# A change to a kernel

A Trainium2 kernel in raw Bass. Each change is traced through the code before it is run; then its result is given, and at the end why.

## The inputs

From the reference program:

~~~python
kernel_name = 'mk_adaln_ffn_d1_seqx_r4_e95f4a'
_drawn_inputs = setup_inputs
def setup_inputs(seed: int=0):
    np.random.seed(seed)
    _w = jnp.asarray
    def _rec_inputs():
        import jax
        import jax.numpy as jnp
        _rk = jax.random.key(seed)
        x = -7.109e-05 + 0.9999 * jax.random.normal(jax.random.fold_in(_rk, 1), (64, 64, 1024), jnp.float32)
        _lenS = 64 - jax.random.randint(jax.random.fold_in(_rk, 7), (64,), 0, max(1, 64 // 4) + 1, jnp.int32)
        _lenS2 = 64 - jax.random.randint(jax.random.fold_in(_rk, 8), (64,), 0, max(1, 64 // 4) + 1, jnp.int32)
        itok_B_0_15 = jax.random.randint(jax.random.fold_in(_rk, 11), (64,), 0, 16, jnp.int32)
        return (x, itok_B_0_15)
    x, itok_B_0_15 = _rec_inputs()
    def _L0_cond_setup():
        import jax, jax.numpy as jnp
        import numpy as np
        B, C, T = (64, 64, 1024)
        S, D = (16, 64)
        key = jax.random.key(seed)
        k1, k2, k3 = jax.random.split(key, 3)
        x = jax.random.normal(k1, (B, C, T), dtype=jnp.float32)
        condition = jax.random.randint(k2, (B,), 0, S, dtype=jnp.int64)
        bound = float(np.sqrt(6.0 / C))
        weights = jax.random.uniform(k3, (S, C, D), dtype=jnp.float32, minval=-bound, maxval=bound)
        return {'x': x, 'condition': condition, 'weights': weights}
    _L0_cond_all = _L0_cond_setup()
    _L0_cond_in = {k: v for k, v in _L0_cond_all.items() if k in ('weights',)}
    del _L0_cond_all
    def _L0_ffn_setup():
        import jax, jax.numpy as jnp
        import numpy as np
        BATCH, SEQ, D = (2, 512, 1024)
        K, TOPK, RANK = (64, 16, 16)
        ALPHA = 32.0
        SCALING = ALPHA / RANK
        key = jax.random.key(seed)
        k1, k2, k3, k4 = jax.random.split(key, 4)
        x = jax.random.normal(k1, (BATCH, SEQ, D), dtype=jnp.float32)
        A = jax.random.normal(k2, (K, RANK, D), dtype=jnp.float32) * 0.02
        B = jax.random.normal(k3, (K, D, RANK), dtype=jnp.float32) * 0.02
        Wr = jax.random.normal(k4, (K, D), dtype=jnp.float32) * 0.02
        return {'x': x, 'A': A, 'B': B, 'Wr': Wr}
    _L0_ffn_all = _L0_ffn_setup()
    _L0_ffn_in = {k: v for k, v in _L0_ffn_all.items() if k in ('A', 'B', 'Wr')}
    del _L0_ffn_all
    return {'x': x, 'itok_B_0_15': itok_B_0_15, 'L0_cond_weights': _L0_cond_in['weights'], 'L0_ffn_A': _L0_ffn_in['A'], 'L0_ffn_B': _L0_ffn_in['B'], 'L0_ffn_Wr': _L0_ffn_in['Wr']}
def setup_inputs(seed=0):
    import zlib
    import numpy as np
    out = dict(_drawn_inputs(seed))
    spreads = {}
    factors = {}
    for name, (base, spread) in spreads.items():
        noise = np.random.default_rng([zlib.crc32(name.encode()), seed]).standard_normal(out[name].shape)
        drawn = base * np.exp(spread * noise) if base else spread * noise
        out[name] = jnp.asarray(drawn.astype(out[name].dtype))
    for name, factor in factors.items():
        out[name] = (out[name] * factor).astype(out[name].dtype)
    return out
~~~

## The kernel

This version passes the check below. Parts that the changes do not touch are left out, as marked.

~~~python
from collections import deque
from contextlib import ExitStack
import concourse.bass as bass
from concourse import mybir
F32 = mybir.dt.float32
F32R = mybir.dt.float32r
I32 = mybir.dt.int32
ALU = mybir.AluOpType
AXIS = mybir.AxisListType
ACT = mybir.ActivationFunctionType
NS = 4
# ... lines 12 to 21 stand in the diff
USES2 = ["G12", "G11", "S2", "S3", "G22", "S1", "S4"]
CHAIN = {"P5", "P3", "P7", "P4", "Q6", "Q7", "Q4", "Q3"}
INTO = {"Q2": (4, 0), "Q1": (4, 0), "Q6": (4, 1), "Q7": (0, 1), "Q4": (0, 0), "Q5": (0, 1), "Q3": (4, 1)}
# ... lines 25 to 32 stand in the diff
         4: ((4, 1), (5, 1)), 5: ((6, 1), (7, 1))}
COND0_ORDER = [t for step in range(6) for t in COND0[step]]
# ... lines 35 to 41 stand in the diff
    if m == 1:
        return [("T1", c) for c in LATE[j]]
# ... lines 44 to 49 left out
        return [("T3", c) for c in (((0, 1), (2, 3), (), ()) if s == 0 else EARLY)[j]]
    if m == 5:
# ... lines 52 to 63 stand in the diff
    at, before, holder, nth = {}, {}, {}, {}
    def take(name, s, c):
        k = spare.popleft()
        at[name, s, c], before[name, s, c], holder[k] = k, holder.get(k), (name, s, c)
        nth[name, s, c] = len(nth) + 1
    def give(name, s):
        spare.extend(at[name, s, c] for c in range(4))
    for c in range(4):
        take("y21", 0, c)
    for s in range(NS):
# ... lines 74 to 85 left out
        for m in range(7):
# ... lines 87 to 94 stand in the diff
            spare.extend(range(NO, NO + 4))
    last = {k: [key for key, place in at.items() if place == k and key[1] == 0][-1] for k in (NO + 4, NO + 5)}
    return at, before, nth, last
AT, BEFORE, NTH, LAST_XO = places()
def tile_done(s, m, j):
# ... lines 100 to 124 stand in the diff
    return 5 + COND0_ORDER.index((i, a))
def rows_all(s, r, a):
    return 4 if (s, r, a) == (0, 0, 1) else rows_number(s, 4 * r + 3, a)
# ... lines 128 to 134 stand in the diff
        def sb(name, shape, dt):
# ... lines 136 to 138 left out
        def sem(name):
            return ctx.enter_context(nc.semaphore(name))
        R = sb("R", [128, 2, 8, 512], F32)
        Cq = sb("Cq", [128, 4, 4, 512], F32)
        Op = sb("Op", [128, NO, 2, 512], F32R)
        Wt = sb("Wt", [128, NW, 2, 512], F32R)
        Q = sb("Q", [128, 8, 1024], F32)
        u = sb("u", [128, 4, 512], F32)
        with nc.sbuf_tensor("BR", [128, 3, 4, 512], F32) as BR:
# ... lines 148 to 150 left out
        with nc.sbuf_tensor("xc", [128, 2, 1024], F32) as xc:
# ... lines 152 to 167 left out
        Pb = pb("Pb", [128, 4, 512])
# ... lines 169 to 171 left out
        p_first, p_second, p_cond, p_two = sem("p_first"), sem("p_second"), sem("p_cond"), sem("p_two")
# ... lines 173 to 175 left out
        a_s, a_sc, a_exp, a_sg, a_wr = sem("a_s"), sem("a_sc"), sem("a_exp"), sem("a_sg"), sem("a_wr")
        v_lo = {name: sem(f"v_lo_{name}") for name in [*USES1, "y12", *USES2]}
        v_wlo = sem("v_wlo")
        v_prod = {name: sem(f"v_{name}") for name in ("P1", "P6", "P7", "P4")}
        v_t1, v_t2, v_t3, v_t4 = sem("v_t1"), sem("v_t2"), sem("v_t3"), sem("v_t4")
        v_asum = sem("v_asum")
# ... lines 182 to 189 stand in the diff
        l_x0 = [[sem(f"l_x0{i}{a}") for a in range(2)] for i in range(8)]
        l_x1 = [sem(f"l_x1{n}") for n in range(4)]
        l_an = [[sem(f"l_an{i}{t}") for t in range(2)] for i in range(8)]
        l_b = [sem(f"l_b{i}") for i in range(4)]
        l_xc = [sem(f"l_xc{i}") for i in range(2)]
        l_w = [sem(f"l_w{i}") for i in range(8)]
        l_q = [sem(f"l_q{i}") for i in range(8)]
        o_q = [sem(f"o_q{i}") for i in range(8)]
# ... lines 198 to 204 stand in the diff
        Wa = xc[:, 0, :].rearrange("p (v d) -> p v d", d=64)
# ... lines 206 to 209 left out
        def s2_place(s, c):
# ... lines 211 to 238 stand in the diff
            return y(k, c, c + 1)[:, 0, :]
        def unit_source(n):
            m, j = n // 4, n % 4
            if m < 7:
                return (Q[:, j, 512:1024], Q[:, j, 0:512], Cq[:, 2, j, :], Q[:, j, 512:1024], Q[:, j, 0:512],
                        Q[:, j + 4, 0:512], Q[:, j + 4, 512:1024])[m]
            return (u[:, j, :], BR[:, 0, j, :], BR[:, 0, j, :], BR[:, 1, j, :], u[:, j, :], BR[:, 0, j, :],
                    BR[:, 2, j, :])[m - 7]
        def w_landed(n):
# ... lines 248 to 255 stand in the diff
            if name == "y12":
# ... lines 257 to 274 stand in the diff
        def x0_load(e, i, a):
# ... lines 276 to 285 left out
        def _(e):
            which_regs = [e.alloc_register(f"w{b}") for b in range(8)]
            loaded = [UNITS]
            def weights_load(used):
                while loaded[0] < BASE[NS] and loaded[0] - NW < used:
                    n = loaded[0]
                    k, had = n % NW, n - NW
# ... lines 293 to 308 stand in the diff
                for b in range(8):
                    i, h = 4 * half + b // 2, b % 2
                    e.wait_ge(p_cond, rows_number(s - 1, i, 0 if s > 1 or i < 4 else 1))
# ... lines 312 to 314 left out
            def x_load(s, i):
                k, n = i % 2, 8 * s + i
                if i >= 2:
                    e.wait_ge(p_cond, rows_number(s, i - 2, 0))
# ... lines 319 to 325 stand in the diff
            def q_load(s, i):
                n = 8 * s + i
                e.dma_start(Q[:, i, :], xf[128 * n:128 * n + 128, :]).then_inc(l_q[i], 16)
# ... lines 329 to 354 left out
            for s in range(NS):
                more = s + 1 < NS
                for m in range(7):
# ... lines 358 to 367 stand in the diff
                            e.dma_start(raws[q].rearrange("p a b -> p (a b)"),
                                        B[(1, 1, 0, 0)[q], (0, 1, 1, 0)[q]]).then_inc(l_b[q], 16)
                        if s and 8 <= step < 16:
                            if step < 12:
                                e.wait_ge(o_q[step - 8], 16 * s)
# ... lines 373 to 386 left out
                        if more and step in (24, 26):
                            x_load(s + 1, (step - 24) // 2)
                        if s == 0:
                            unit_store(4 + step)
# ... lines 391 to 404 stand in the diff
                                row = 128 * (8 * s + 4 + 2 * n)
                                e.dma_start(of[row:row + 256, lo:hi].rearrange("(i p) n -> p i n", p=128),
                                            Q[:, 4 + 2 * n:6 + 2 * n, lo:hi]).then_inc(o_two[n], 16)
                        elif name in ("Q1", "Q5", "Q3"):
                            e.wait_ge(v_out, out_done(s, m, i))
# ... lines 410 to 419 left out
        def _(e):
# ... lines 421 to 460 left out
            def second(s, m, i):
# ... lines 462 to 471 stand in the diff
                            e.wait_ge(v_wlo, n + 1)
                    for a, z in ((0, 0), (0, 1), (1, 0)):
                        t = e.matmul(Pb[:, i, :], part((USES2[m], s, c), a)[:, 128 * i:128 * i + 128], Wt[:, k, z, :],
                                     start=fresh and (c, a, z) == (0, 0, 0), stop=(c, a) == (3, 1),
# ... lines 476 to 496 stand in the diff
                t.then_inc(p_two, 1)
            def score(name, s, a, begin):
                for c in range(4):
                    e.wait_ge(v_lo[name], 4 * s + c + 1)
# ... lines 501 to 517 left out
            for s in range(NS):
                more = s + 1 < NS
# ... lines 520 to 561 left out
                                cond_half(0, x0[i], i, a)
# ... lines 563 to 574 stand in the diff
                                cond_half(s + 1, xc[:, k % 2, :], k, a)
        @block.scalar
        def _(e):
            def place_free(key):
                if BEFORE[key]:
                    e.wait_ge(*operand_used(*BEFORE[key]))
                elif AT[key] == NO + 4:
                    e.wait_ge(v_wbd, 16)
                elif NO <= AT[key] < NO + 4:
# ... lines 584 to 598 stand in the diff
                    e.wait_ge(o_t[n % NW], 16 * (n // NW))
                e.copy(Wt[:, n % NW, 0, :], unit_source(n)).then_inc(a_whi, 1)
            def cond_copy(s, i, a):
                v = rows_number(s, i, a)
                e.wait_ge(p_cond, v)
# ... lines 604 to 628 left out
            def hi_second(name, s, c):
# ... lines 630 to 632 left out
                elif name == "G11":
                    e.wait_ge(v_gate[3], 4 * s + c + 1)
                elif name == "S2":
# ... lines 636 to 651 stand in the diff
            x1_load(e, 3)
            e.dma_start(Q[64:128, 0, 512:1024], A[0, 64:128, 512:1024]).then_inc(l_an[0][1], 16)
# ... lines 654 to 682 left out
            for s in range(NS):
                more = s + 1 < NS
                for m, name in enumerate(FIRST):
                    for j in range(4):
                        if s == 0:
# ... lines 688 to 693 left out
                                e.wait_ge(l_b[3], 16)
# ... lines 695 to 702 stand in the diff
                            if h:
# ... lines 704 to 719 left out
                        if (m, j) in ((2, 3), (4, 3) if s else (5, 0)):
                            h = 2 * s + (m > 3)
                            e.wait_ge(p_gturn, h + 1)
                            if s:
                                e.wait_ge(v_gate[3 if h % 2 else 0], 4 * s)
                            elif h == 0:
                                e.wait_ge(v_wr, 1)
                            e.copy(SG[:, h % 2, :], T[:, :, :].rearrange("p a n -> p (a n)")).then_inc(a_sg, 1)
                        if name in a_prod and (s == 0 or j % 2):
# ... lines 729 to 735 stand in the diff
                            e.copy(Cq[:, {"P2": 1, "P1": 0, "P5": 3, "P3": 2}[name], j + 1 - n:j + 1, :],
                                   Pb[:, j + 1 - n:j + 1, :]).then_inc(a_prod[name], n)
# ... lines 738 to 740 left out
                for m in range(7):
                    for i in range(steps(s, m)):
                        step = 4 * m + i
                        if s == 0 and m < 6:
# ... lines 745 to 753 left out
                                e.wait_ge(v_bsum["T1b"], i + 1)
# ... lines 755 to 764 stand in the diff
        def _(e):
            def add(to, one, two, on, op=ALU.add, n=1):
                e.tensor_tensor(to, one, two, op).then_inc(on, n)
# ... lines 768 to 803 stand in the diff
            def sum_t1(s):
                e.wait_ge(v_lo["y11"], 4 * s + 4)
# ... lines 806 to 817 left out
            def sums_a(j):
                A11, A12, A21, S1 = Q[:, j, 0:512], Q[:, j, 512:], Q[:, j + 4, 0:512], Cq[:, 2, j, :]
# ... lines 820 to 841 left out
            def sum_s2(s, c):
                e.wait_ge(v_gate[0], 4 * s + c + 1)
                e.wait_ge(v_gate[3], 4 * s + c + 1)
# ... lines 845 to 851 stand in the diff
                which = [e.snap(r, min_val=0, max_val=15) for r in first_regs]
                for b in range(8):
                    i, h = 4 * half + b // 2, b % 2
# ... lines 855 to 897 left out
            def drain_first(s, m, j):
# ... lines 899 to 901 left out
                name, P = FIRST[m], Pb[:, j + 1 - n:j + 1, :]
                if name == "P1":
                    e.wait_ge(a_prod["P1"], 4 * s + j + 1)
                    e.wait_ge(a_prod["P2"], 4 * s + j + 1)
                    to = Cq[:, 1, j + 1 - n:j + 1, :]
                    add(to, P, to, v_prod["P1"], n=n)
                elif name in v_prod:
# ... lines 909 to 911 left out
                    to = Cq[:, q, j + 1 - n:j + 1, :]
                    add(to, P, to, v_prod[name], n=n)
            def drain_second(s, m, i):
# ... lines 915 to 917 left out
                tile, half = INTO[name][0] + i, INTO[name][1]
                to, P = Q[:, tile - 1:tile + 1, 512 * half:512 * half + 512], Pb[:, i - 1:i + 1, :]
                e.wait_ge(p_second, tile_done2(s, m, i))
                e.wait_ge(l_q[tile - 1], 16 * (s + 1))
                e.wait_ge(l_q[tile], 16 * (s + 1))
# ... lines 923 to 937 stand in the diff
            for c in range(4):
                lo("y21", 0, c)
# ... lines 940 to 947 left out
            for s in range(NS):
                for m in range(7):
                    for j in range(4):
# ... lines 951 to 955 left out
                        if m != 4:
# ... lines 957 to 964 stand in the diff
                            else:
# ... lines 966 to 1004 left out
                        if (s, m, j) == (0, 0, 3):
# ... lines 1006 to 1018 stand in the diff
                                e.wait_ge(v_wlo, 29 + c)
                                e.wait_ge(v_bsum["T2b"], c + 1)
                                add(u[:, c, :], u[:, c, :], BR[:, 0, c, :], v_bsum["T4b"], ALU.subtract)
                            if step in (3, 4, 5, 6):
                                n = step - 3
                                e.wait_ge(v_wlo, 33 + n)
# ... lines 1025 to 1031 left out
                        if m == 0:
# ... lines 1033 to 1035 left out
                            e.wait_ge(v_gate[1], 4 * s + c + 1)
                            add(q[0], q[0], q[1], v_s1)
                            if c == 3:
                                e.wait_ge(v_s1, 4 * s + 1)
                                sum_s2(s, 0)
# ... lines 1041 to 1048 stand in the diff
                                    sum_s2(s, c + 1)
# ... lines 1050 to 1056 stand in the diff
                        elif s + 1 < NS:
                            lo("y21", s + 1, c)
                        drain_second(s, m, c)
def kernel(x, itok_B_0_15, L0_cond_weights, L0_ffn_A, L0_ffn_B, L0_ffn_Wr):
# ... lines 1061 to 1072 left out
    for name, a in given.items():
        a = np.ascontiguousarray(a)
        arrays[f"in_{name}"] = a
        args.append(nc.dram_tensor(f"in_{name}", a.shape, mybir.dt.from_np(a.dtype), kind="ExternalInput").ap())
    args.append(nc.dram_tensor("out_0", (64, 64, 1024), F32, kind="ExternalOutput").ap())
# ... lines 1078 to 1080 left out
~~~

## The check

Each version is built for the chip and then run in the instruction-level simulator with its race detector on. The run must end, and the outputs must be finite and agree with the reference within bounds. A version can fail by a data race, a semaphore race, a deadlock, NaN or inf, wrong values, a read of memory that it has not written, or a refusal by the build. The simulator fills memory that was never written with NaN and refuses most reads of bytes that still belong to an earlier tile.

## Change 1, to the kernel above

~~~diff
--- before.py
+++ after.py
@@ -12,10 +12,15 @@
 NW = 9
 NO = 8
 UNITS = 56
-BASE = [0, 56, 115, 174, 233]
 WARM = 11
 SPREAD = [1, 3, 4, 7, 16, 18, 20, 22]
 SENT = -3.4028234663852886e38
+TWO = [(), (4, 6), (4, 6), (4, 6)]
+LEVEL = (4, 6)
+USED = [[*range(28)] + [n for m in range(7) for n in (
+    range(56 + 7 * LEVEL.index(m), 63 + 7 * LEVEL.index(m)) if m in TWO[s] else range(28 + 4 * m, 32 + 4 * m))]
+    for s in range(NS)]
+BASE = [sum(len(u) for u in USED[:s]) for s in range(NS + 1)]
 FIRST = ["P2", "P1", "P5", "P3", "P6", "P7", "P4"]
 SECOND = ["Q2", "Q1", "Q6", "Q7", "Q4", "Q5", "Q3"]
 USES1 = ["y21", "y11", "T1", "y22", "T2", "T3", "T4"]
@@ -25,8 +30,9 @@
 FORMS = ["b11", "b21", "t2", "t1", "t3", "b22", "t4"]
 BANK2 = [1, 0, 1, 2, 1, 2, 1]
 INTO2 = [(0, 0), (0, 0), (0, 1), (1, 1), (1, 1), (0, 1), (1, 0)]
+SUMS2 = ["t1", "t2", "t3", "t4"]
 MADE = [0, 6, 1, 4, 2, 3, 5]
-MADE_AT = [0, 2, 4, 6, 12, 13, 15]
+MADE_AT = {4: [20, 21, 22, 23, 24, 25, 26], 6: [0, 2, 4, 6, 12, 13, 15]}
 HEAD = [(0, 0, 0), (0, 0, 1), (1, 0, 0), (1, 0, 1), (2, 0, 0), (0, 1, 0), (1, 1, 0), (2, 0, 1), (3, 0, 0), (2, 1, 0),
         (3, 1, 0), (3, 0, 1)]
 COND0 = {0: ((0, 0), (1, 0)), 1: ((2, 0), (3, 0)), 2: ((4, 0), (5, 0)), 3: ((6, 0), (7, 0)),
@@ -35,7 +41,14 @@
 EARLY, LATE = ((0, 1), (2,), (3,), ()), ((), (0,), (1,), (2, 3))
 NONE = ((), (), (), ())
 def steps(s, m):
-    return 7 if s and m == 6 else 4
+    return 7 if m in TWO[s] else 4
+def cond_step(s, m, i):
+    step = 4 * m + i
+    if s + 1 == NS or i > 3:
+        return None
+    if s == 0:
+        return SPREAD.index(step) if step in SPREAD else None
+    return step // 3 if step in range(2, 24, 3) else None
 def splits_first(s, m, j):
     if m == 0:
         return [("y11", c) for c in (((), (), (0, 1), (2, 3)) if s == 0 else EARLY)[j]]
@@ -52,12 +65,16 @@
         return [("T4", c) for c in EARLY[j]]
     return [("G12", j)]
 def splits_second(s, m, c):
-    if m < 5 or m == 5 and s == 0:
+    if m == 3 and 4 in TWO[s]:
+        return [("G22", k) for k in ((0, 1), (2,), (3,), (4,))[c]]
+    if m == 4 and 4 in TWO[s]:
+        return [("G22", c + 5)] if c < 2 else [("S1", c - 2)] if c < 6 else []
+    if m == 5 and 6 in TWO[s]:
+        return [("S4", k) for k in ((0,), (1, 2), (3,), (4,))[c]]
+    if m == 6 and 6 in TWO[s]:
+        return [("S4", c + 5)] if c < 2 else [("y21", c - 2)] if c < 6 and s + 1 < NS else []
+    if m < 6:
         return [(USES2[m + 1], c)]
-    if m == 5:
-        return [("S4", k) for k in ((0,), (1, 2), (3,), (4,))[c]]
-    if s:
-        return [("S4", c + 5)] if c < 2 else [("y21", c - 2)] if c < 6 and s + 1 < NS else []
     return [("y21", c)] if s + 1 < NS else []
 def places():
     spare = deque([*range(NO), NO + 4, NO + 5])
@@ -87,8 +104,8 @@
             for i in range(steps(s, m)):
                 for name, c in splits_second(s, m, i):
                     take(name, s + (name == "y21"), c)
-                if s and m == 6:
-                    spare.append(at["S4", s, i])
+                if m in TWO[s]:
+                    spare.append(at[USES2[m], s, i])
                 elif i == 3:
                     give(USES2[m], s)
         if s == 0:
@@ -100,25 +117,34 @@
     return 49 * s + 7 * m + (j + 1 if j < 3 else 7)
 def chunk_done(s, m, c):
     return 49 * s + 7 * m + 4 + c
+def chunk_done2(s, m, c):
+    return 7 * sum(k not in TWO[r] for r in range(s + 1) for k in range(7 if r < s else m)) + 4 + c
 def tile_done2(s, m, i):
-    return tile_done(s, m, i) - 7 * max(s - 1, 0)
-def chunk_done2(s, m, c):
-    return chunk_done(s, m, c) - 7 * max(s - 1, 0)
-def form_done(s, k):
-    return 7 * (s - 1) + k + 1
+    return chunk_done2(s, m, 0) - 4 + (i + 1 if i < 3 else 7)
+def form_done(s, m, k):
+    return 7 * level_before(s, m) + k + 1
+def level_before(s, m):
+    return sum(len(TWO[r]) for r in range(s)) + TWO[s].index(m)
 def split_done(name, s, c):
-    return 4 * s + c + 1 if name != "S4" or s == 0 else 7 * s - 3 + c + 1
+    m = USES2.index(name) if name in USES2 else 0
+    return sum(steps(r, m) for r in range(s)) + c + 1
+def outs():
+    order = []
+    for s in range(NS):
+        for m in range(7):
+            if m in TWO[s]:
+                order += [(s, m, 0, 0), (s, m - 1, 3, 1), *((s, m, i, 0) for i in range(1, 7))]
+            elif m + 1 in TWO[s]:
+                order += [(s, m, i, r) for i, r in ((0, 0), (1, 0), (0, 1), (1, 1), (2, 0), (3, 0), (2, 1))]
+            else:
+                order += [(s, m, i, 0) for i in range(4)]
+    return {key: n + 1 for n, key in enumerate(order)}
+OUTS = outs()
 def out_done(s, m, i, r=0):
-    if s == 0:
-        return 4 * m + i + 1
-    base = 28 + 35 * (s - 1)
-    return base + (28 + i if m == 6 else 20 + 2 * i - i % 2 + 2 * r if m == 5 else 4 * m + i) + 1
+    return OUTS[s, m, i, r]
 def unit_use(n):
     s = max(s for s in range(NS) if BASE[s] <= n)
-    return s, n - BASE[s]
-def unit_kept(n):
-    s, i = unit_use(n)
-    return i + 4 if s and i >= 52 else i
+    return s, USED[s][n - BASE[s]]
 def rows_number(s, i, a):
     if s:
         return 16 * s + 2 * i + 2 - a
@@ -128,7 +154,7 @@
 def f(t):
     return t.bitcast(F32)
 def adaln_ffn(nc, x, cond, wts, A, B, Wr, ident, out):
-    Wd = nc.dram_tensor("Wd", (UNITS + 7, 128, 1024), F32, kind="Internal").ap()
+    Wd = nc.dram_tensor("Wd", (UNITS + 14, 128, 1024), F32, kind="Internal").ap()
     xf = x.rearrange("b c t -> (b c) t")
     of = out.rearrange("b c t -> (b c) t")
     with ExitStack() as ctx:
@@ -182,8 +208,8 @@
         v_bsum = {name: sem(f"v_{name}") for name in ("T1b", "T2b", "T3b", "T4b")}
         v_gate = [sem(f"v_gate{q}") for q in range(4)]
         v_s1, v_s2, v_s3, v_s4 = sem("v_s1"), sem("v_s2"), sem("v_s3"), sem("v_s4")
-        v_two, v_twow, v_twolo = sem("v_two"), sem("v_twow"), sem("v_twolo")
-        a_twohi = sem("a_twohi")
+        v_two = sem("v_two")
+        v_wsum, v_made, a_made = sem("v_wsum"), sem("v_made"), sem("a_made")
         v_out, v_top, v_wbd, v_wr = sem("v_out"), sem("v_top"), sem("v_wbd"), sem("v_wr")
         g_zero = sem("g_zero")
         l_cn, l_id, l_wr = sem("l_cn"), sem("l_id"), sem("l_wr")
@@ -198,7 +224,7 @@
         l_t = [sem(f"l_t{i}") for i in range(NW)]
         o_t = [sem(f"o_t{i}") for i in range(NW)]
         o_two = [sem("o_two0"), sem("o_two1")]
-        o_form = [sem("o_form0"), sem("o_form1")]
+        o_made = [sem("o_made0"), sem("o_made1")]
         block = ctx.enter_context(nc.Block())
         raws = [BR[:, 0], BR[:, 1], BR[:, 2], u]
         x0 = [raws[i // 2][:, 2 * (i % 2):2 * (i % 2) + 2, :].rearrange("p a b -> p (a b)") for i in range(8)]
@@ -211,28 +237,37 @@
             return u[:, c, :] if s else R[:, 1, 4 + c, :]
         def part(key, a):
             k = AT[key]
-            if key[0] == "S4" and key[1]:
+            if key[0] in USES2 and USES2.index(key[0]) in TWO[key[1]]:
                 return (Op[:, k, a, :] if k < NO else Ox[:, k - NO, a, :]).rearrange("p (c n) -> p c n", n=256)
             return Op[:, k, a, :] if k < NO else Ox[:, k - NO, a, :] if k < NO + 4 else Xo[:, k - NO - 4, a, :]
         def quarter(block, name):
             c, n = {"b11": (0, 0), "b12": (0, 1), "b21": (1, 0), "b22": (1, 1), "t1": (0, 1), "t2": (0, 0),
                     "t3": (1, 1), "t4": (1, 0)}[name]
             return block[:, 2 * c:2 * c + 2, 256 * n:256 * n + 256]
-        def weight2(k):
+        def weight2(m, k):
             c, n = [(0, 0), (1, 0), (1, 1), (0, 0), (0, 1), (1, 0), (1, 1)][k]
-            return raws[2][:, 2 * c:2 * c + 2, 256 * n:256 * n + 256]
-        def made(k, a):
-            return xc[:, MADE.index(k) % 2, 512 * a:512 * a + 512].rearrange("p (c n) -> p c n", n=256)
-        def out2(r):
-            t, n = INTO2[r]
-            return Q[:, 4 + 2 * n:6 + 2 * n, 512 + 256 * t:768 + 256 * t]
+            return (u if m == 4 else raws[2])[:, 2 * c:2 * c + 2, 256 * n:256 * n + 256]
+        def made(m, n):
+            return raws[1][:, 2 * (n % 2):2 * (n % 2) + 2, :].rearrange("p a n -> p (a n)") if m == 4 else xc[:, n % 2, :]
+        def made_before(m):
+            return 7 * LEVEL.index(m)
+        def stored(m, n):
+            return o_made[n % 2], 16 * (n // 2 + 1) + (64, 48)[n % 2] * LEVEL.index(m)
+        def made_part(m, n, a):
+            return made(m, n)[:, 512 * a:512 * a + 512].rearrange("p (c n) -> p c n", n=256)
+        def out2(m, r):
+            (tile, half), (t, n) = INTO[SECOND[m]], INTO2[r]
+            at = 512 * half + 256 * t
+            return Q[:, tile + 2 * n:tile + 2 * n + 2, at:at + 256]
+        def places2(m):
+            return (Cq[:, 1, :, :], Cq[:, 3, :, :]) if m == 4 else (Cq[:, 2, :, :], u[:, :, :])
         def source(name, s, c):
             if s == 0 and name == "y21":
                 return banks[c]
             if name == "S2":
                 return s2_place(s, c)
-            if name == "S4" and s:
-                return quarter(Cq[:, 2 if FORMS[c][0] == "b" else 3, :, :], FORMS[c])
+            if name in USES2 and USES2.index(name) in TWO[s]:
+                return quarter(places2(USES2.index(name))[FORMS[c][0] == "t"], FORMS[c])
             if name in ("G12", "G22", "G11", "S1", "S3", "S4"):
                 return Cq[:, {"G12": 2, "G22": 1, "G11": 3, "S1": 0, "S3": 3, "S4": 2}[name], c, :]
             k = {"y11": 0, "T1": 0, "T2": 0, "y21": 1, "T4": 1, "y12": 2, "T3": 2, "y22": 3}[name]
@@ -248,8 +283,8 @@
             return 16 * len([i for i in range(UNITS, n + 1) if i % NW == n % NW])
         def w_used(n):
             s, i = unit_use(n)
-            if s and i >= 52:
-                return p_two, form_done(s, i - 52)
+            if i >= UNITS:
+                return p_two, form_done(s, LEVEL[(i - UNITS) // 7], (i - UNITS) % 7)
             m, j = i // 4, i % 4
             return (p_first, tile_done(s, m, j)) if m < 7 else (p_second, chunk_done2(s, m - 7, j))
         def operand_used(name, s, c):
@@ -257,18 +292,18 @@
                 return p_score, 7 * s + 4 + c
             if name in USES1:
                 return p_first, chunk_done(s, USES1.index(name), c)
-            if name == "S4" and s:
-                return p_two, form_done(s, c)
+            if USES2.index(name) in TWO[s]:
+                return p_two, form_done(s, USES2.index(name), c)
             return p_second, chunk_done2(s, USES2.index(name), c)
         def bank_read(s, m, j, second):
             if second and m or not second and not m:
                 s, m, second = (s, m - 1, True) if second else (s - 1, 6, True)
             else:
                 m, second = (6, False) if second else (m - 1, False)
-            if second and m == 6 and s:
-                return v_out, (out_done(s, 6, 1), out_done(s, 6, 6), out_done(s, 6, 5), out_done(s, 5, 3, 1))[j]
+            if second and m in TWO[s]:
+                return v_out, (out_done(s, m, 1), out_done(s, m, 6), out_done(s, m, 5), out_done(s, m - 1, 3, 1))[j]
             if second:
-                return v_out, out_done(s, m, j, 1)
+                return v_out, out_done(s, m, j)
             return (v_prod if FIRST[m] in v_prod else a_prod)[FIRST[m]], 4 * s + j + 1
         def an_landed(i, a):
             return (l_an[i][0], 16) if i >= 4 else (l_an[i][a], 32 if (i, a) == (0, 1) else 16)
@@ -293,16 +328,20 @@
                     e.wait_ge(*w_used(had))
                     if had < UNITS:
                         e.wait_ge(o_t[k], 16 * (had // NW + 1))
-                    i = unit_kept(n)
+                    i = unit_use(n)[1]
                     if n < BASE[2] and i < UNITS:
                         e.wait_ge(o_t[i % NW], 16 * (i // NW + 1))
                     elif n < BASE[2]:
-                        e.wait_ge(o_form[MADE.index(i - UNITS) % 2], 16 * (MADE.index(i - UNITS) // 2 + 1))
+                        m, at = LEVEL[(i - UNITS) // 7], MADE.index((i - UNITS) % 7)
+                        e.wait_ge(*stored(m, at))
                     e.dma_start(f(Wt[:, k, :, :]).rearrange("p a b -> p (a b)"), Wd[i]).then_inc(l_t[k], 16)
                     loaded[0] += 1
             def unit_store(n):
                 e.wait_ge(v_wlo, n + 1)
                 e.dma_start(Wd[n], f(Wt[:, n % NW, :, :]).rearrange("p a b -> p (a b)")).then_inc(o_t[n % NW], 16)
+            def made_store(m, n):
+                e.wait_ge(v_made, made_before(m) + n + 1)
+                e.dma_start(Wd[UNITS + 7 * LEVEL.index(m) + MADE[n]], made(m, n)).then_inc(o_made[n % 2], 16)
             def cond_weights(s, half):
                 e.load(which_regs, cnd[0:1, 16 * s + 8 * half:16 * s + 8 * half + 8])
                 which = [e.snap(r, min_val=0, max_val=15) for r in which_regs]
@@ -319,7 +358,7 @@
                 elif s > 1:
                     e.wait_ge(p_cond, rows_number(s - 1, 6 + i, 0))
                     if s == 2:
-                        e.wait_ge(o_form[i], (64, 48)[i])
+                        e.wait_ge(*stored(6, 6 - i))
                 else:
                     e.wait_ge(*operand_used(*LAST_XO[NO + 4 + k]))
                 e.dma_start(xc[:, k, :], xf[128 * n:128 * n + 128, :]).then_inc(l_xc[k], 16)
@@ -358,10 +397,8 @@
                     for j in range(4):
                         step = 4 * m + j
                         weights_load(BASE[s] + step)
-                        if s == 1 and step - 1 in MADE_AT:
-                            n = MADE_AT.index(step - 1)
-                            e.wait_ge(v_twolo, n + 1)
-                            e.dma_start(Wd[UNITS + MADE[n]], xc[:, n % 2, :]).then_inc(o_form[n % 2], 16)
+                        if s == 1 and step - 1 in MADE_AT[6]:
+                            made_store(6, MADE_AT[6].index(step - 1))
                         if s == 0 and 6 <= step < 10:
                             q = 9 - step
                             e.wait_ge(a_rows, max(rows_all(0, q // 2, 0), rows_all(0, q // 2, 1)))
@@ -391,14 +428,16 @@
                 for m, name in enumerate(SECOND):
                     for i in range(steps(s, m)):
                         step = 4 * m + i
-                        weights_load(BASE[s] + 28 + 4 * m + (i if s and m == 6 else 0))
+                        weights_load(BASE[s] + USED[s].index(UNITS + 7 * LEVEL.index(m) + i if m in TWO[s] else 28 + 4 * m))
+                        if s == 0 and step - 1 in MADE_AT[4]:
+                            made_store(4, MADE_AT[4].index(step - 1))
                         if s == 0 and m < 6:
                             unit_store(32 + step)
-                        if more and step in (SPREAD if s == 0 else range(2, 24, 3)):
-                            k = SPREAD.index(step) if s == 0 else step // 3
+                        k = cond_step(s, m, i)
+                        if k is not None:
                             if k + 2 < 8:
                                 x_load(s + 1, k + 2)
-                        if s and m == 6:
+                        if m == 6 and m in TWO[s]:
                             if i in (1, 5, 6):
                                 e.wait_ge(v_out, out_done(s, 6, i))
                                 n, lo, hi = {1: (0, 512, 768), 5: (1, 512, 1024), 6: (0, 768, 1024)}[i]
@@ -462,10 +501,10 @@
                 fresh = SECOND[m] not in CHAIN
                 e.wait_ge(*bank_read(s, m, i, True))
                 for c in range(4):
-                    n = BASE[s] + 28 + 4 * m + c
+                    n = BASE[s] + USED[s].index(28 + 4 * m + c)
                     k = n % NW
                     if i == 0:
-                        e.wait_ge(v_lo[USES2[m]], 4 * s + c + 1)
+                        e.wait_ge(v_lo[USES2[m]], split_done(USES2[m], s, c))
                         if s:
                             e.wait_ge(l_t[k], w_landed(n))
                         else:
@@ -476,21 +515,22 @@
                                      skip_group_check=not fresh)
                     if i == 3 or c == 3:
                         t.then_inc(p_second, 1)
-            def two(s, k):
-                at = (BASE[s] + 52 + k) % NW
-                e.wait_ge(v_lo["S4"], split_done("S4", s, k))
-                e.wait_ge(l_t[at], w_landed(BASE[s] + 52 + k))
+            def two(s, m, k):
+                n = BASE[s] + USED[s].index(UNITS + 7 * LEVEL.index(m) + k)
+                at = n % NW
+                e.wait_ge(v_lo[USES2[m]], split_done(USES2[m], s, k))
+                e.wait_ge(l_t[at], w_landed(n))
                 if k == 0:
-                    e.wait_ge(v_out, out_done(s, 5, 1, 1))
+                    e.wait_ge(v_out, out_done(s, m - 1, 1, 1))
                 elif k == 3:
-                    e.wait_ge(v_out, out_done(s, 5, 3, 1))
+                    e.wait_ge(v_out, out_done(s, m - 1, 2, 1))
                 elif k > 1:
-                    e.wait_ge(v_out, out_done(s, 6, {2: 0, 4: 2, 5: 3, 6: 4}[k]))
+                    e.wait_ge(v_out, out_done(s, m, {2: 0, 4: 2, 5: 3, 6: 4}[k]))
                 for i in range(2):
                     for c in range(2):
                         for a, z in ((0, 0), (0, 1), (1, 0)):
                             t = e.matmul(Pb[:, BANK2[k], 256 * i:256 * i + 256],
-                                         part(("S4", s, k), a)[:, c, 128 * i:128 * i + 128],
+                                         part((USES2[m], s, k), a)[:, c, 128 * i:128 * i + 128],
                                          Wt[:, at, z, 256 * c:256 * c + 256],
                                          start=k in (0, 1, 3) and (i, c, a, z) == (0, 0, 0, 0),
                                          stop=(c, a) == (1, 1), skip_group_check=True)
@@ -563,12 +603,12 @@
                 for m in range(7):
                     for i in range(steps(s, m)):
                         step = 4 * m + i
-                        if s and m == 6:
-                            two(s, i)
+                        if m in TWO[s]:
+                            two(s, m, i)
                         else:
                             second(s, m, i)
-                        if more and step in (SPREAD if s == 0 else range(2, 24, 3)):
-                            k = SPREAD.index(step) if s == 0 else step // 3
+                        k = cond_step(s, m, i)
+                        if k is not None:
                             e.wait_ge(l_w[k], 32 * (s + 1))
                             e.wait_ge(l_xc[k % 2], 16 * (4 * s + k // 2 + 1 + (k % 2 == 0)))
                             for a in (1, 0):
@@ -584,15 +624,16 @@
                     e.wait_ge(v_wlo, UNITS)
             def hi(name, s, c):
                 e.copy(part((name, s, c), 0), source(name, s, c)).then_inc(a_hi, 1)
-            def made_hi(n):
-                k = MADE[n]
+            def made_hi(m, n):
                 if n >= 2:
-                    e.wait_ge(o_form[n % 2], 16 * (n // 2))
+                    e.wait_ge(*stored(m, n - 2))
+                elif m == 6:
+                    e.wait_ge(p_cond, rows_number(1, 6 + n, 0))
                 else:
-                    e.wait_ge(p_cond, rows_number(1, 6 + n, 0))
+                    e.wait_ge(v_wlo, 52)
                 if n > 2:
-                    e.wait_ge(v_twow, n - 2)
-                e.copy(made(k, 0).bitcast(F32R), weight2(k)).then_inc(a_twohi, 1)
+                    e.wait_ge(v_wsum, 4 * LEVEL.index(m) + n - 2)
+                e.copy(made_part(m, n, 0).bitcast(F32R), weight2(m, MADE[n])).then_inc(a_made, 1)
             def unit_hi(n):
                 if n >= NW:
                     e.wait_ge(*w_used(n - NW))
@@ -636,16 +677,16 @@
                     e.wait_ge(v_s2, 4 * s + c + 1)
                 elif name == "S3":
                     e.wait_ge(v_s3, 4 * s + c + 1)
+                elif name == "G22" and (4 not in TWO[s] or FORMS[c][0] == "b"):
+                    e.wait_ge(v_gate[1], 4 * s + 4)
                 elif name == "G22":
-                    e.wait_ge(v_gate[1], 4 * s + c + 1)
+                    e.wait_ge(v_two, 4 * level_before(s, 4) + SUMS2.index(FORMS[c]) + 1)
                 elif name == "S1":
                     e.wait_ge(v_s1, 4 * s + c + 1)
-                elif name == "S4" and s == 0:
-                    e.wait_ge(v_s4, c + 1)
-                elif name == "S4" and FORMS[c][0] == "b":
-                    e.wait_ge(v_s4, 4 * s + 4)
+                elif name == "S4" and (6 not in TWO[s] or FORMS[c][0] == "b"):
+                    e.wait_ge(v_s4, 4 * s + 4 if s else c + 1)
                 elif name == "S4":
-                    e.wait_ge(v_two, 4 * s - 4 + {"t3": 1, "t2": 2, "t1": 3, "t4": 4}[FORMS[c]])
+                    e.wait_ge(v_two, 4 * level_before(s, 6) + SUMS2.index(FORMS[c]) + 1)
                 hi(name, s, c)
             e.dma_start(Wa, wts).then_inc(l_xc[0], 16)
             x1_load(e, 1)
@@ -695,8 +736,8 @@
                             unit_hi(n)
                         for key in splits_first(s, m, j):
                             hi_first(key[0], s, key[1])
-                        if s == 1 and 4 * m + j in MADE_AT:
-                            made_hi(MADE_AT.index(4 * m + j))
+                        if s == 1 and 4 * m + j in MADE_AT[6]:
+                            made_hi(6, MADE_AT[6].index(4 * m + j))
                         if (m, j) in ((1, 3), (3, 3) if s else (4, 0)):
                             h = 2 * s + (m > 1)
                             e.wait_ge(v_top, 10 * h + 3)
@@ -729,7 +770,7 @@
                             n = 2 if s else 1
                             e.wait_ge(p_first, tile_done(s, m, j))
                             if s:
-                                e.wait_ge(v_lo["S4"], split_done("S4", s - 1, j if s == 1 else 6))
+                                e.wait_ge(v_lo["S4"], split_done("S4", s - 1, steps(s - 1, 6) - 1))
                             elif name == "P3":
                                 e.wait_ge(v_wlo, 9 + j)
                                 e.wait_ge(v_asum, 4 * j + 3)
@@ -755,10 +796,12 @@
                             elif m == 5:
                                 e.wait_ge(l_b[2], 16)
                             unit_hi(32 + step)
+                        if s == 0 and step in MADE_AT[4]:
+                            made_hi(4, MADE_AT[4].index(step))
                         for name, c in splits_second(s, m, i):
                             hi_second(name, s + (name == "y21"), c)
-                        if more and step in (SPREAD if s == 0 else range(2, 24, 3)):
-                            k = SPREAD.index(step) if s == 0 else step // 3
+                        k = cond_step(s, m, i)
+                        if k is not None:
                             for a in (1, 0):
                                 cond_copy(s + 1, k, a)
         @block.vector
@@ -768,36 +811,42 @@
             def lo(name, s, c):
                 e.wait_ge(a_hi, NTH[name, s, c])
                 add(part((name, s, c), 1), source(name, s, c), f(part((name, s, c), 0)), v_lo[name], ALU.subtract)
-            def made_lo(n):
-                k = MADE[n]
-                e.wait_ge(a_twohi, n + 1)
-                add(made(k, 1).bitcast(F32R), weight2(k), made(k, 0), v_twolo, ALU.subtract)
-                a11, a12, a21, a22 = (raws[2][:, 2 * c:2 * c + 2, 256 * h:256 * h + 256]
-                                      for h in range(2) for c in range(2))
+            def made_lo(m, n):
+                e.wait_ge(a_made, made_before(m) + n + 1)
+                add(made_part(m, n, 1).bitcast(F32R), weight2(m, MADE[n]), made_part(m, n, 0), v_made, ALU.subtract)
+                a11, a12, a21, a22 = weight2(m, 0), weight2(m, 1), weight2(m, 4), weight2(m, 6)
                 if n == 1:
-                    e.wait_ge(v_wlo, UNITS)
-                    add(a21, a11, a21, v_twow, ALU.subtract)
+                    if m == 6:
+                        e.wait_ge(v_wlo, UNITS)
+                    add(a21, a11, a21, v_wsum, ALU.subtract)
                 elif n == 2:
-                    e.wait_ge(v_twolo, 3)
-                    e.wait_ge(v_twow, 1)
-                    add(a22, a22, a21, v_twow, ALU.subtract)
-                    e.wait_ge(v_twow, 2)
-                    add(a11, a22, a11, v_twow)
-                    add(a12, a12, a22, v_twow, ALU.subtract)
-            def sums_two(s, n):
-                b, t = Cq[:, 2, :, :], Cq[:, 3, :, :]
-                if n == 0:
-                    e.wait_ge(v_s4, 4 * s + 4)
-                    e.wait_ge(v_lo["S3"], 4 * s + 4)
-                    add(quarter(t, "t3"), quarter(b, "b22"), quarter(b, "b12"), v_two, ALU.subtract)
-                elif n == 1:
-                    e.wait_ge(v_two, 4 * s - 3)
-                    add(quarter(t, "t2"), quarter(t, "t3"), quarter(b, "b11"), v_two)
-                elif n == 2:
-                    add(quarter(t, "t1"), quarter(b, "b12"), quarter(b, "b11"), v_two, ALU.subtract)
+                    e.wait_ge(v_made, made_before(m) + 3)
+                    e.wait_ge(v_wsum, 4 * LEVEL.index(m) + 1)
+                    add(a22, a22, a21, v_wsum, ALU.subtract)
+                    e.wait_ge(v_wsum, 4 * LEVEL.index(m) + 2)
+                    add(a11, a22, a11, v_wsum)
+                elif n == 3:
+                    add(a12, a12, a22, v_wsum, ALU.subtract)
+            def sums_two(s, m, name):
+                b, to = places2(m)
+                n = 4 * level_before(s, m)
+                if name == "t1":
+                    if m == 4:
+                        e.wait_ge(v_gate[1], 4 * s + 4)
+                        e.wait_ge(v_lo["S3"], 4 * s + 2)
+                    else:
+                        e.wait_ge(v_s4, 4 * s + 4)
+                    add(quarter(to, "t1"), quarter(b, "b12"), quarter(b, "b11"), v_two, ALU.subtract)
+                elif name == "t2":
+                    e.wait_ge(v_two, n + 1)
+                    add(quarter(to, "t2"), quarter(b, "b22"), quarter(to, "t1"), v_two, ALU.subtract)
+                elif name == "t3":
+                    if m == 4:
+                        e.wait_ge(v_lo["S3"], 4 * s + 4)
+                    add(quarter(to, "t3"), quarter(b, "b22"), quarter(b, "b12"), v_two, ALU.subtract)
                 else:
-                    e.wait_ge(v_two, 4 * s - 2)
-                    add(quarter(t, "t4"), quarter(b, "b21"), quarter(t, "t2"), v_two, ALU.subtract)
+                    e.wait_ge(v_two, n + 2)
+                    add(quarter(to, "t4"), quarter(b, "b21"), quarter(to, "t2"), v_two, ALU.subtract)
             def unit_lo(n):
                 e.wait_ge(a_whi, n + 1)
                 add(Wt[:, n % NW, 1, :], unit_source(n), f(Wt[:, n % NW, 0, :]), v_wlo, ALU.subtract)
@@ -845,7 +894,9 @@
                 if s == 0:
                     e.wait_ge(v_t3, 1)
                 elif s == 1:
-                    e.wait_ge(v_wlo, 45 + c)
+                    e.wait_ge(v_made, 7)
+                else:
+                    e.wait_ge(v_lo["S4"], split_done("S4", s - 1, 6))
                 add(s2_place(s, c), Cq[:, 0, c, :], Cq[:, 3, c, :], v_s2, ALU.subtract)
             def cond_first(half):
                 e.load(first_regs, cnd[0:1, 8 * half:8 * half + 8])
@@ -923,15 +974,30 @@
                 if name in ("Q1", "Q5", "Q3"):
                     e.wait_ge(v_out, out_done(s, {"Q1": 0, "Q5": 3, "Q3": 2}[name], i))
                 add(to, P, to, v_out, n=2)
-                if s and name == "Q5":
-                    to = Q[:, 3 + i:5 + i, 512:1024]
-                    e.wait_ge(v_out, out_done(s, 2, i))
-                    add(to, P, to, v_out, n=2)
-            def drain_two(s, r):
-                e.wait_ge(p_two, form_done(s, r))
-                before = {1: 0, 4: 3, 5: 2}
-                e.wait_ge(v_out, out_done(s, 6, before[r]) if r in before else out_done(s, 5, 1 if r in (0, 6) else 3, 1))
-                add(out2(r), Pb[:, BANK2[r], :].rearrange("p (i n) -> p i n", n=256), out2(r), v_out)
+                if m + 1 in TWO[s]:
+                    tile, half = INTO[SECOND[m + 1]][0] + i, INTO[SECOND[m + 1]][1]
+                    if name == "Q5":
+                        e.wait_ge(v_out, out_done(s, 2, i))
+                    if i == 1:
+                        to = Q[:, tile - 1:tile + 1, 512 * half:512 * half + 512]
+                        add(to, P, to, v_out, n=2)
+                    else:
+                        to = Q[:, tile - 1, 512 * half:512 * half + 512]
+                        add(to, Pb[:, 2, :], to, v_out)
+            def drain_two(s, m, r):
+                e.wait_ge(p_two, form_done(s, m, r))
+                if r in (1, 4, 5):
+                    e.wait_ge(v_out, out_done(s, m, {1: 0, 4: 3, 5: 2}[r]))
+                elif r in (0, 6):
+                    e.wait_ge(v_out, out_done(s, m - 1, 1, 1))
+                else:
+                    e.wait_ge(v_out, out_done(s, m - 1, 3, 1))
+                to = out2(m, r)
+                add(to, Pb[:, BANK2[r], :].rearrange("p (i n) -> p i n", n=256), to, v_out)
+                if r == 0:
+                    tile, half = INTO[SECOND[m]]
+                    to = Q[:, tile + 3, 512 * half:512 * half + 512]
+                    add(to, Pb[:, 3, :], to, v_out)
             first_regs = [e.alloc_register(f"v{b}") for b in range(8)]
             e.wait_ge(l_cn, 16)
             cond_first(0)
@@ -957,8 +1023,8 @@
                             for name, c in splits_first(s, m, j):
                                 if (name, m) != ("G12", 6):
                                     lo(name, s, c)
-                        if s == 1 and 4 * m + j in MADE_AT:
-                            made_lo(MADE_AT.index(4 * m + j))
+                        if s == 1 and 4 * m + j in MADE_AT[6]:
+                            made_lo(6, MADE_AT[6].index(4 * m + j))
                         if m == 0 and j == 3:
                             if s:
                                 sum_t1(s)
@@ -1006,13 +1072,15 @@
                             sum_t1(0)
                 for m in range(7):
                     for c in range(steps(s, m)):
-                        if s and m == 6:
+                        if m in TWO[s]:
                             for name, k in splits_second(s, m, c):
                                 lo(name, s + (name == "y21"), k)
-                            drain_two(s, c)
+                            drain_two(s, m, c)
                             continue
                         step = 4 * m + c
                         q = [Cq[:, k, c, :] for k in range(4)]
+                        if s == 0 and step in MADE_AT[4]:
+                            made_lo(4, MADE_AT[4].index(step))
                         if s == 0 and m < 6:
                             unit_lo(32 + step)
                             if m == 2:
@@ -1041,8 +1109,15 @@
                         elif m < 6:
                             for name, k in splits_second(s, m, c):
                                 lo(name, s, k)
-                            if s and (m, c) in ((4, 1), (4, 2), (4, 3), (5, 0)):
-                                sums_two(s, 4 * m + c - 17)
+                            if s:
+                                if m == 2:
+                                    e.wait_ge(v_lo["G12"], 4 * s + c + 1)
+                                    e.wait_ge(v_lo["S2"], 4 * s + c + 1)
+                                    add(q[2], q[2], s2_place(s, c), v_s4, ALU.subtract)
+                                for k, name in {(2, 2): ((4, "t1"),), (2, 3): ((4, "t2"), (4, "t3")), (3, 1): ((4, "t4"),),
+                                                (3, 2): ((6, "t1"),), (3, 3): ((6, "t2"),), (5, 0): ((6, "t3"),),
+                                                (5, 1): ((6, "t4"),)}.get((m, c), ()):
+                                    sums_two(s, k, name)
                             if m == 1:
                                 if c < 3:
                                     e.wait_ge(v_s1, 4 * s + c + 2)
@@ -1050,7 +1125,7 @@
                                 e.wait_ge(v_lo["G11"], 4 * s + c + 1)
                                 e.wait_ge(v_s2, 4 * s + c + 1)
                                 add(q[3], q[1], s2_place(s, c), v_s3, ALU.subtract)
-                            elif m == 3:
+                            elif m == 3 and s == 0:
                                 e.wait_ge(v_lo["G12"], 4 * s + c + 1)
                                 e.wait_ge(v_lo["S2"], 4 * s + c + 1)
                                 add(q[2], q[2], s2_place(s, c), v_s4, ALU.subtract)
~~~

### Trace

1. The hunks, in order.
- Constants: `TWO`, `LEVEL`, `USED`, `BASE` = 0, 56, 118, 180, 242. `MADE_AT` now has two lists. `cond_step` replaces the SPREAD tests.
- `splits_second` and `places`: G22 now has seven forms for s≥1, like S4.
- Counters: `chunk_done2`, `tile_done2`, `form_done`, `split_done`, `OUTS`, `unit_use`. `Wd` has UNITS+14 rows.
- Semaphores: `v_wsum`, `v_made`, `a_made`, `o_made` replace `v_twow`, `v_twolo`, `a_twohi` and `o_form`.
- Places: `weight2(4)` is `u`, the `made(4)` staging is `raws[1]`, and the t sums go to Cq[3] (m=4) or `u` (m=6).
- Sync: `made_store` for both levels. PE: `two(s, m, k)`. Scalar: new waits.
- Vector: `made_lo`, `sums_two`, `sum_s2`, `drain_second`, `drain_two`, and S4 sums moved to m=2 for s≥1.

2. Units. For s=1, `USED` is 28 + 16 (28..43) + 7 (56..62) + 4 (48..51) + 7 (63..69) = 62, which matches BASE steps of 62. The highest row is 69 and Wd has 70. In `weights_load`, m=5 gives index 51, after form unit 50. `w_used` sends ids ≥56 to `LEVEL[(i - UNITS) // 7]`; id 62 gives level 4, form 6. These agree.

3. p_second gets 7 per ordinary m. `chunk_done2(1,5,0)` = 7·(7+5−1)+4 = 81, and tile 0 gives 78. PE has issued 11 ordinary products before it, 77 increments, so 78 is right.

4. v_out. Before a level product, vector does at i=1 the main add (n=2) and the extra add (n=2), then at i=3 the main add (n=2) and the extra add for bank 2 only. That is (0,0),(1,0),(0,1),(1,1),(2,0),(3,0),(2,1), as `outs` lists. `drain_two` r=0 adds the form, then bank 3: (m,0,0), (m−1,3,1). They match.

5. PSUM. Can form 3 overwrite a bank being read? It writes bank 2 and waits for `out_done(s, m - 1, 2, 1)`, the last read of bank 2. Bank 3 is read later in r=0, but no form uses it (BANK2 holds 0, 1, 2). The next `second(s,5,3)` waits for `out_done(s, m - 1, 3, 1)`. Bank 1 waits for 0, 2, 4 before forms 2, 4, 6; bank 2 waits for 3 before 5. Each form's matmul follows the read of its bank. The Trainium skill's PSUM page says `first_mm` clears written bits of the whole bank; starts occur on forms 0, 1, 3 only, once per bank, with bits set for both 256-column halves by that form's later matmuls.

6. Destinations. r=2 and r=3 touch tiles 2, 3 and wait for (m−1,3,1). r=1, 4, 5 wait for their predecessors 0, 3, 2 on the same quarter, and r=6 for (m−1,1,1). The bank 3 add goes to Q[tile+3]: for m=6 the `out_done(s, 2, i)` wait at i=3 precedes it, and for m=4 the tile 3 `l_q` wait precedes it. Closed.

7. Algebra. t1=b12−b11, t2=b22−t1, t3=b22−b12, t4=b21−t2. The old t2=t3+b11 is the same expression. `v_two` follows t1..t4, four per level, and `SUMS2` uses that order.

8. Level 4 sums. t1 at (2,2) writes Cq[3], blocks 0..1. `v_lo["S3"]` ≥ 4s+2 covers S3 chunks 0, 1. t2 writes the same blocks; t3 waits for 4s+4 and writes blocks 2..3. t4 follows at (3,1). Scalar needs t2 at (3,1), t1 at (3,2), t3 at (3,3), t4 at (4,1): all made earlier in vector's order.

9. Level 6 sums write `u`, where S2 lives. t1 waits for `v_s4` ≥ 4s+4; those sums waited for `v_lo["S2"]` and are the last readers. S3's reads preceded its splits at m=2. The next `sum_s2` waits for all seven S4 splits. Closed.

10. Making weights. n=1 writes a21; n=2 waits for `v_made` 3 and `v_wsum` 1, writes a22, then a11 after 2; n=3 writes a12. Scalar n=3..6 waits for sums 1..4 and reads a21, a22, a11, a12. For level 4, `u` was last split as units 44..47, and scalar waits for `v_wlo` 52. `sum_s2(1, c)` rewrites `u` after `v_made` 7.

11. Does step 20..27 of s=0 deadlock? Scalar at 22 needs store 0, which sync issues at 21 after `v_made` 1. At 22, sync stores n=1 before any wait for an output that vector adds at 23; vector at 23 needs `a_made` 4, which needs store 1, already issued. The same holds at 24 (store 3 before its output wait) and 26. At step 24 `weights_load` waits for p_second of (0,5,3), which needs drains through step 19 only. No cycle appears.

12. The `o_made` counts. Level 4 leaves 64 and 48. Store (6,0) can be in flight with (4,6), since nothing printed separates them. Can a wait pass on the wrong one? The next wait on `o_made[0]` is scalar's `stored(6,0)` = 80, the full sum of both; store (6,2) follows it. Sync's later `stored(4,6)` ≥ 64 comes after `made_store(6, 2)`, whose `v_made` chain includes the 80 wait. It cannot be met early. For `o_made[1]` the value is 64, likewise the full sum. `x_load` at s=2 waits for 128 and 96, the totals.

13. Staging in `raws[1]`. Its printed unit source is 40..43, well before `v_wlo` 52. Who reuses it? The declaration of Ox is left out; if it overlays BR from the start, places NO+2 and NO+3 are the two slots. For s=1, y11 would take four older places and T1 the Ox ones, with T1 chunks 2, 3 at step 7. Scalar's made_hi(6,2) at step 4 and made_hi(6,3) at step 6 wait for 80 and 64, so the last level 4 stores are over first. The overlay and the omitted `splits_first` lines cannot be confirmed.

14. Operand places. `places` takes G22 forms in the same order as scalar and vector split them and releases each after its form; while G22 is live, places peak at 9 (S3 4 + G22 5) at m=3, under 12. `cond_step` returns None for i>3, so the three extra m=4 steps do not repeat a conditioning step. P2's copy over Cq waits for the last S4 split of the previous round, later than every G22 split.

15. Weighing: no fault follows from the printed lines. The riskiest access is the reuse of `raws[1]` while its last stores may run, closed through `e.wait_ge(*stored(m, n - 2))` at s=1 if the hidden layout is as described. The shared `o_made` counts come next, closed by full-sum waits. The forecast is a pass.

Verdict before the run: it passes the check (chance of passing: 79 in 100).

### Result

The version passed the check.

## Why change 1 passed

A near version deadlocked:

~~~text
DeadlockException: Deadlock detected!
simulate(): machine quiescent with 19 timeline(s) still parked — deadlock:
  Core 0: DVE waits for ACT, ACT waits for SP, SP waits for DVE.
  Core 0: DVE is stuck at I-7895 (TensorTensor, kernel.py:810): a_hi (Sem107) is 62 and must be >= 63. ACT I-6232 (TensorCopy, kernel.py:626) would add 1, but comes 3 instructions after I-6228, where ACT is stuck; 195 more instructions would add to it.
  Core 0: ACT is stuck at I-6228 (EventSemaphore, just before kernel.py:636): o_made0 (Sem254) is 32 and must be >= 48. SP I-420 (DMACopy
~~~

From that version to this one:

~~~diff
--- before.py
+++ after.py
@@ -1080,8 +1080,8 @@
                         step = 4 * m + c
                         q = [Cq[:, k, c, :] for k in range(4)]
+                        if s == 0 and step in MADE_AT[4]:
+                            made_lo(4, MADE_AT[4].index(step))
                         if s == 0 and m < 6:
                             unit_lo(32 + step)
-                            if step in MADE_AT[4]:
-                                made_lo(4, MADE_AT[4].index(step))
                             if m == 2:
                                 e.wait_ge(v_wlo, 29 + c)
~~~

The riskiest place is the chain that makes the level-4 weights. For each n, scalar's `made_hi` adds to `a_made`, vector's `made_lo` adds to `v_made`, sync's `made_store` adds 16 to `o_made[n % 2]`, and `made_hi(4, n + 2)` waits for that store. `MADE_AT[4]` is steps 20 to 26, and steps 24, 25 and 26 belong to m = 6.

The near version called `made_lo` inside `if s == 0 and m < 6:`, so vector made only n = 0 to 3 and `v_made` stopped at 4. Sync's `made_store(4, 4)` needs 5. On `o_made[0]` only stores 0 and 2 had run, giving 32, while `made_hi(4, 6)` waits for `stored(4, 4)` = 48. That is the printed `o_made0` of 32 against 48. Vector then waits for `a_hi` 63, an addition that stands behind ACT's stuck wait. The message is cut at SP, so its wait on `v_made` is likely, not shown.

The passing version tests `if s == 0 and step in MADE_AT[4]:` outside that guard, so all seven `made_lo` calls run and `v_made` reaches 7, which `sum_s2` also needs at s = 1. The deciding rule comes from the code: every wait value needs its increments to be issued. The simulator's pass proves nothing about the chip.

The trace in hindsight. The forecast was right. Step 11 carried it: it walked steps 20 to 27 through scalar, sync and vector and found no cycle. It never said that `made_lo` must lie outside `m < 6` for n = 4, 5 and 6, which is the point the near version fails on. Recounting gives the same numbers: 62 units per later round, 81 and 78 for p_second, 80 and 64 for the first level-6 stores, 128 and 96 for `x_load`. Step 13 rested on left-out lines and a guess about the overlay of Ox; the run reported no fault there, which does not confirm that layout. Step 14's limit of 12 places also rested on left-out lines.

To carry over. When a producer, a store and a consumer on three engines follow one list of steps, check for each entry of the list that every engine's call lies outside guards such as `m < 6` that would drop the last entries, and count each semaphore to its final value.
